# A change to a kernel

A Trainium2 kernel in Tile for eight cores. Each change is traced through the code before it is run; then its result is given, and at the end why.

## The inputs

From the reference program:

~~~python
kernel_name = 'mk_xattn_ffn_d1_seqx_r8_e41e6f'
~~~

The reference program's inputs, by name, type and shape, before any split over the cores:

~~~text
x: bfloat16 [32, 64, 256]
ctx_2048: bfloat16 [32, 64, 256]
L0_ffn_gate_kernel: bfloat16 [256, 8]
L0_ffn_w0_kernel: bfloat16 [8, 256, 512]
L0_ffn_w1_kernel: bfloat16 [8, 256, 512]
L0_ffn_wo_kernel: bfloat16 [8, 512, 256]
~~~

## The kernel

This version passes the check below.

~~~python
import numpy as np
from concourse import mybir, bass
ACT = mybir.ActivationFunctionType
ALU = mybir.AluOpType
AX = mybir.AxisListType
BF = mybir.dt.bfloat16
F32 = mybir.dt.float32
I32 = mybir.dt.int32
NE, D, M = 8, 256, 512
NT, NH, C = 2, 16, 64
NWARM = 6
SAFE = 60.0
def input_shard_spec():
    m = ("core_a", "core_b", "hbm")
    return {"x": (m, None, None), "ctx_2048": (m, None, None)}
def _consts():
    p = np.arange(128)
    ident = np.eye(128)
    tri = (p[:, None] < p[None, :]).astype(np.float32) - 256.0 * np.eye(128)
    hm = (p[:, None] // 8 == np.arange(NH)[None, :]).astype(np.float32)
    iota = np.broadcast_to(np.arange(C) - 256.0, (128, C))
    ones = np.full((128, 128), 1.0 / D)
    blk = (p[:, None] // 8 == p[None, :] // 8).astype(np.float32)
    low = np.broadcast_to(np.tril(np.ones((NE, NE)), -1).reshape(1, -1), (128, NE * NE))
    return hm, np.concatenate([ident, tri, iota, ones, blk, low], axis=1)
def kernel(tc, ins, outs):
    nc = tc.nc
    x, ctx = ins["x"], ins["ctx_2048"]
    gate, w0, w1, wo = (ins["L0_ffn_" + n + "_kernel"] for n in ("gate", "w0", "w1", "wo"))
    out = outs[0]
    import ml_dtypes
    hm_np, k_np = _consts()
    kd = nc.inline_tensor(k_np.astype(ml_dtypes.bfloat16), name="kconst")
    hd = nc.inline_tensor(hm_np.astype(np.float32), name="kheads")
    KW = k_np.shape[1]
    ENG = mybir.EngineType
    with tc.tile_pool(name="cst", bufs=1) as cst, tc.tile_pool(name="wts", bufs=1) as wts, \
            tc.tile_pool(name="act", bufs=1) as act, tc.tile_pool(name="pt", bufs=4) as ptp, \
            tc.tile_pool(name="ps", bufs=3, space=bass.MemoryType.PSUM) as ps, \
            tc.tile_pool(name="po", bufs=1, space=bass.MemoryType.PSUM) as po, \
            tc.tile_pool(name="pm", bufs=1, space=bass.MemoryType.PSUM) as pm:
        xs = act.tile([128, NT, 256], BF, name="xs")
        cs = act.tile([128, NT, 256], BF, name="cs")
        kc = cst.tile([128, KW], BF, name="kc")
        hm = cst.tile([128, NH], F32, name="hm")
        gb = wts.tile([128, 2, NE], BF, name="gb")
        xv = x[:, :, :].flatten_outer_dims().rearrange("(t p) d -> p t d", t=NT)
        cv = ctx[:, :, :].flatten_outer_dims().rearrange("(t p) d -> p t d", t=NT)
        nc.sync.dma_start(out=xs[:, 0], in_=xv[:, 0])
        nc.scalar.dma_start(out=cs[:], in_=cv)
        nc.sync.dma_start(out=hm[:], in_=hd[:, :])
        nc.sync.dma_start(out=xs[:, 1], in_=xv[:, 1])
        nc.sync.dma_start(out=kc[:], in_=kd[:, :])
        nc.sync.dma_start(out=gb[:], in_=gate[:, :].rearrange("(k p) e -> p k e", p=128))
        ident, tri = kc[:, 0:128], kc[:, 128:256]
        iota, ones, blk = kc[:, 256:256 + C], kc[:, 256 + C:384 + C], kc[:, 384 + C:512 + C]
        low = kc[:, 512 + C:512 + C + NE * NE].rearrange("p (a b) -> p a b", a=NE)
        w0s, w1s, wos = [], [], []
        wall = [wts.tile([128, NE * 1024], BF, name=f"wall{i}") for i in range(3)]
        for e in range(NE):
            a, b, c = (w[:, e * 1024:(e + 1) * 1024].rearrange("p (k m) -> p k m", k=k)
                       for w, k in zip(wall, (2, 2, 4)))
            nc.sync.dma_start(out=a, in_=w0[e].rearrange("(k p) m -> p k m", p=128))
            nc.sync.dma_start(out=b, in_=w1[e].rearrange("(k p) m -> p k m", p=128))
            nc.sync.dma_start(out=c, in_=wo[e].rearrange("(k p) d -> p k d", p=128))
            w0s.append(a), w1s.append(b), wos.append(c)
        warm = cst.tile([128, 512], BF, name="warm")
        e0 = cst.tile([128, 2], F32, name="e0")
        eps = cst.tile([128, 1], F32, name="eps")
        q = act.tile([128, NT, 256], BF, name="q")
        kma = [act.tile([128, NH * 256], BF, name=f"km{t}") for t in range(NT)]
        kms = [[kma[t][:, h * 256:(h + 1) * 256] for h in range(NH)] for t in range(NT)]
        vTa = act.tile([128, NT, 2, NH, 9], BF, name="vT")
        vT = [vTa[:, t] for t in range(NT)]
        xT = [act.tile([128, 2, 128], BF, name=f"xT{t}") for t in range(NT)]
        gh = wts.tile([128, 2, NE], BF, name="gh")
        gl = wts.tile([128, 2, NE], BF, name="gl")
        mv = [act.tile([128, 2], F32, name=f"mv{t}") for t in range(NT)]
        rs = [act.tile([128, 1], F32, name=f"rs{t}") for t in range(NT)]
        xg = [[act.tile([128, NE, C], BF, name=f"xg{t}{c}") for c in range(2)] for t in range(NT)]
        DT = [act.tile([128, 4, 128], BF, name=f"DT{t}") for t in range(NT)]
        mine = [act.tile([128, 256], BF, name=f"mine{t}") for t in range(3)]
        every = [act.tile([128, 8, 256], BF, name=f"every{t}") for t in range(3)]
        V, A, G, PE = nc.vector, nc.scalar, nc.gpsimd, nc.tensor
        def stats(src, dst, tag):
            st = act.tile([128, 6], F32, name="st" + tag)
            V.bn_stats(st[:], src)
            yield
            V.bn_aggr(dst, st[:])
        def rsqrt_steps(dst, var, tag):
            v = act.tile([128, 1], F32, name="v" + tag)
            y = act.tile([128, 1], F32, name="y" + tag)
            z = act.tile([128, 1], F32, name="z" + tag)
            a = act.tile([128, 1], F32, name="a" + tag)
            b = act.tile([128, 1], F32, name="b" + tag)
            V.tensor_scalar(v[:], var, 1e-5, 256.0, ALU.add, ALU.mult)
            yield
            V.tensor_scalar(y[:].bitcast(I32), v[:].bitcast(I32), -0.5, float(0x5F3759DF), ALU.mult, ALU.add)
            yield
            V.scalar_tensor_tensor(a[:], y[:], v[:], y[:], ALU.mult, ALU.mult)
            yield
            V.scalar_tensor_tensor(z[:], a[:], -3.0, y[:], ALU.add, ALU.mult)
            yield
            V.scalar_tensor_tensor(b[:], z[:], v[:], z[:], ALU.mult, ALU.mult)
            yield
            V.scalar_tensor_tensor(dst, b[:], -12.0, z[:], ALU.add, ALU.mult)
        def mkq(t):
            V.tensor_scalar(q[:, t], xs[:, t], mv[t][:, 0:1], rs[t][:], ALU.subtract, ALU.mult)
        def mkkm(t, h, eng=V):
            eng.tensor_scalar_mul(kms[t][h], cs[:, t, :], hm[:, h:h + 1])
        def mkT(src, tag):
            tp = (pm if tag == "m" else po).tile([128, NT, 2, 128], BF, name="tp", tag=tag)
            for t in range(NT):
                for c in range(2):
                    PE.transpose(tp[:, t, c, :], src[:, t, c * 128:(c + 1) * 128], ident)
            return tp
        def cpv(tp, t):
            V.tensor_copy(vT[t][:, :, :, 0:8], tp[:, t].rearrange("p c (h e) -> p c h e", e=8))
        def mkgate():
            gm = pm.tile([128, NE], F32, name="gm", tag="m")
            gf = wts.tile([128, 2, NE], F32, name="gf")
            for c in range(2):
                PE.matmul(gm[:], ones, gb[:, c, :], start=c == 0, stop=c == 1)
            V.tensor_tensor(gf[:], gb[:], gm[:].unsqueeze(1).broadcast_to([128, 2, NE]), ALU.subtract)
            V.tensor_copy(gh[:], gf[:])
            V.tensor_tensor(gl[:], gf[:], gh[:], ALU.subtract)
        class Chain:
            def __init__(self, t, ops):
                self.t, self.ops = t, ops
            def norm(self):
                t, ops = self.t, self.ops
                rc = act.tile([128, 2, NH], F32, name=f"rc{t}")
                on = act.tile([128, 2, NH, 8], BF, name=f"on{t}")
                V.reciprocal(rc[:], ops[:, :, :, 8])
                V.tensor_tensor(on[:], ops[:, :, :, 0:8],
                                rc[:].unsqueeze(3).broadcast_to([128, 2, NH, 8]), ALU.mult)
                self.onf = on[:].rearrange("p c h e -> p c (h e)")
            def resid(self):
                t = self.t
                tgt = pm.tile([128, 256], F32, name="xps", tag="m")
                for mc in range(2):
                    o = tgt[:, mc * 128:(mc + 1) * 128]
                    PE.matmul(o, xT[t][:, mc], ident, start=mc == 0, stop=False, skip_group_check=True)
                    PE.matmul(o, self.onf[:, mc], ident, start=False, stop=True, skip_group_check=True)
                self.x1 = tgt[:]
                if t == 0:
                    x1 = act.tile([128, 256], F32, name="x1")
                    V.tensor_copy(x1[:], tgt[:])
                    self.x1 = x1[:]
            def small(self, shape, dt, name):
                if self.t == 0:
                    return pm.tile(shape, dt, name=name, tag="m")
                return po.tile(shape, dt, name=name, tag="o")
            def logit(self):
                t = self.t
                self.lg = self.small([128, NE], F32, "lg")
                k = 0
                for src in (xT[t][:], self.onf):
                    for c in range(2):
                        for g in (gh, gl):
                            PE.matmul(self.lg[:], src[:, c, :], g[:, c, :], start=k == 0, stop=k == 7)
                            k += 1
            def top2(self):
                t = self.t
                self.L = act.tile([128, NE], F32, name=f"L{t}")
                self.mx = act.tile([128, 8], F32, name=f"mx{t}")
                self.mask = act.tile([128, NE], BF, name=f"mask{t}")
                self.mv2 = act.tile([128, 2], F32, name=f"mv2{t}")
                self.rs2 = act.tile([128, 1], F32, name=f"rs2{t}")
                sg = stats(self.x1, self.mv2[:], f"h{t}")
                next(sg)
                V.tensor_copy(self.L[:], self.lg[:])
                next(sg, None)
                V.max(self.mx[:], self.L[:])
                self.rq = rsqrt_steps(self.rs2[:], self.mv2[:, 1:2], f"h{t}")
                next(self.rq)
                V.tensor_scalar(self.mask[:], self.L[:], self.mx[:, 1:2], None, ALU.is_ge)
                next(self.rq)
            def rank(self):
                self.pp = self.small([128, NE], F32, "pp")
                PE.matmul(self.pp[:], tri, self.mask[:], start=True, stop=True)
            def onehot(self):
                t = self.t
                next(self.rq)
                self.Dm = act.tile([128, NE, C], BF, name=f"D{t}")
                V.scalar_tensor_tensor(self.Dm[:], iota.unsqueeze(1).broadcast_to([128, NE, C]), 0.0,
                                       self.pp[:].unsqueeze(2).broadcast_to([128, NE, C]),
                                       ALU.add, ALU.is_equal, accum_out=placed[:, t:t + 1])
                next(self.rq)
            def xhat(self):
                t = self.t
                next(self.rq)
                next(self.rq, None)
                self.xh = act.tile([128, 256], BF, name=f"xh{t}")
                V.tensor_scalar(self.xh[:], self.x1, self.mv2[:, 0:1], self.rs2[:], ALU.subtract, ALU.mult)
                self.dd = act.tile([128, 1], F32, name=f"dd{t}")
                V.scalar_tensor_tensor(self.dd[:], self.mx[:, 0:1], self.mx[:, 1:2], self.rs2[:],
                                       ALU.subtract, ALU.mult)
            def gather(self):
                t = self.t
                xps = []
                for c in range(2):
                    xp = ps.tile([128, NE, C], F32, name="xp", tag="s")
                    PE.matmul(xp[:].rearrange("p e s -> p (e s)"), self.xh[:, c * 128:(c + 1) * 128],
                              self.Dm[:].rearrange("p e s -> p (e s)"), start=True, stop=True)
                    if t == 0 or c == 1:
                        V.tensor_copy(xg[t][c][:], xp[:])
                    else:
                        A.copy(xg[t][c][:], xp[:])
            def weight(self):
                t = self.t
                th = act.tile([128, 1], F32, name=f"th{t}")
                A.activation(th[:], self.dd[:], ACT.Tanh, scale=0.5)
                self.th = th
            def weight2(self):
                t, th = self.t, self.th
                c2 = act.tile([128, 1], F32, name=f"c2{t}")
                cw = act.tile([128, NE], F32, name=f"cw{t}")
                G.tensor_scalar(c2[:], th[:], -0.5, 0.5, ALU.mult, ALU.add)
                G.tensor_scalar(cw[:], self.L[:], self.mx[:, 0:1], th[:], ALU.is_ge, ALU.mult)
                cwb = act.tile([128, NE], BF, name=f"cwb{t}")
                G.tensor_scalar(cwb[:], cw[:], c2[:], None, ALU.add)
                self.Dw = act.tile([128, NE, C], BF, name=f"Dw{t}")
                G.tensor_tensor(self.Dw[:], self.Dm[:], cwb[:].unsqueeze(2).broadcast_to([128, NE, C]), ALU.mult)
            def dtr(self):
                t = self.t
                pool, tag = (po, "o") if t == 0 else (pm, "m")
                dt_ = pool.tile([128, 4, 128], BF, name="dt_", tag=tag)
                for k in range(4):
                    PE.transpose(dt_[:, k], self.Dw[:, 2 * k:2 * k + 2, :].rearrange("p e s -> p (e s)"), ident)
                A.copy(DT[t][:], dt_[:])
        class Moe:
            def __init__(self, t):
                self.t = t
                self.hp, self.its = {}, {}
                self.ysb = [act.tile([128, 256], BF, name=f"ysb{t}{k}") for k in range(4)]
                self.acc = None
            def h(self, k, hs=(0, 1)):
                t = self.t
                hp = ps.tile([128, 2, 2, 2, 2, C], F32, name="hp", tag="s")
                for b in hs:
                    self.hp[k, b] = hp
                    for wi, ws in ((0, w0s), (1, w1s)):
                        for j in range(2):
                            e = 2 * k + j
                            for mm in range(2):
                                mc = 2 * b + mm
                                for c in range(2):
                                    PE.matmul(hp[:, wi, b, mm, j, :], ws[e][:, c, mc * 128:(mc + 1) * 128],
                                              xg[t][c][:, e, :], start=c == 0, stop=c == 1)
            def gs(self, k, hs=(0, 1)):
                si = ptp.tile([128, 2, 2, 2, C], BF, name="si")
                lo, hi = hs[0], hs[-1] + 1
                A.activation(si[:, lo:hi], self.hp[k, lo][:, 0, lo:hi], ACT.Silu)
                self.its[k, lo] = si
            def gm(self, k, hs=(0, 1)):
                lo, hi = hs[0], hs[-1] + 1
                it = ptp.tile([128, 2, 2, 2, C], BF, name="it")
                V.tensor_tensor(it[:, lo:hi], self.its[k, lo][:, lo:hi], self.hp[k, lo][:, 1, lo:hi], ALU.mult)
                for b in hs:
                    self.its[k, b] = it
            def g(self, k, hs=(0, 1)):
                self.gs(k, hs)
                self.gm(k, hs)
            def y(self, k, hs=(0, 1)):
                if hs[0] == 0:
                    self.yp = ps.tile([128, 256], F32, name="yp", tag="s")
                yp = self.yp[:]
                for b in hs:
                    for mm in range(2):
                        mc = 2 * b + mm
                        for j in range(2):
                            PE.matmul(yp[j * 64:(j + 1) * 64, :], self.its[k, b][:, b, mm, j, :],
                                      wos[2 * k + j][:, mc, :], start=mc == 0, stop=mc == 3)
                if hs[-1] == 1:
                    A.copy(self.ysb[k][:], yp)
            def parts(self):
                if self.t == 0:
                    return [(self.acc[0], slice(0, 128))]
                return [(self.acc[0], slice(0, 64)), (self.acc[1], slice(64, 128))]
            def base(self, onf):
                self.acc = [po.tile([128, 256], F32, name="acc", tag="o")]
                if self.t == 1:
                    self.acc.append(pm.tile([128, 256], F32, name="accb", tag="m"))
                for acc, p in self.parts():
                    PE.matmul(acc[p], ident[:, p], xs[:, self.t], start=True, stop=False, skip_group_check=True)
                for mc in range(2):
                    for acc, p in self.parts():
                        PE.matmul(acc[p, mc * 128:(mc + 1) * 128], onf[:, mc, p], ident,
                                  start=False, stop=False, skip_group_check=True)
            def s(self, k):
                for acc, p in self.parts():
                    PE.matmul(acc[p], DT[self.t][:, k, p], self.ysb[k][:], start=False, stop=k == 3,
                              skip_group_check=True)
            def fin(self):
                if self.t == 0:
                    V.tensor_copy(mine[0][:], self.acc[0][:])
                else:
                    A.copy(mine[2][64:128], self.acc[1][64:128])
                    V.tensor_copy(mine[1][0:64], self.acc[0][0:64])
        placed = act.tile([128, NT], F32, name="placed")
        ok = act.tile([128, 4], F32, name="ok")
        okp = act.tile([128, 1], BF, name="okp")
        peak = act.tile([128, 2, NT], F32, name="peak")
        bnd = act.tile([128, NT], F32, name="bnd")
        flag = act.tile([128, 1], I32, name="flag")
        def square(i, src):
            sq = act.tile([128, NT, 256], BF, name=f"sq{i}")
            V.tensor_tensor(sq[:], src[:], src[:], ALU.mult)
            return sq
        def bound(i, sq):
            nb = pm.tile([128, NT, 256], F32, name="nb", tag="m")
            PE.matmul(nb[:].rearrange("p t d -> p (t d)"), blk, sq[:].rearrange("p t d -> p (t d)"),
                      start=True, stop=True)
            V.tensor_reduce(peak[:, i], nb[:], AX.X, ALU.max)
        def verdict():
            G.tensor_tensor(bnd[:], peak[:, 0], peak[:, 1], ALU.mult)
            G.tensor_scalar(ok[:, 0:2], bnd[:], 8.0 * SAFE * SAFE, None, ALU.is_le)
            G.tensor_scalar(ok[:, 2:4], placed[:], 2.0, None, ALU.is_equal)
            G.tensor_tensor(ok[:, 0:2], ok[:, 0:2], ok[:, 2:4], ALU.mult)
            G.tensor_tensor(okp[:], ok[:, 0:1], ok[:, 1:2], ALU.mult)
        def raise_flag():
            fl = pm.tile([128, 1], F32, name="fl", tag="m")
            PE.matmul(fl[:], ones, okp[:], start=True, stop=True)
            V.tensor_scalar(flag[:], fl[:], 0.5, None, ALU.not_equal)
        def keepwarm(n):
            kw = ps.tile([128, 512], F32, name="kw", tag="s")
            for _ in range(n):
                PE.matmul(kw[:], warm[:, 0:128], warm[:], start=True, stop=True)
        def slow():
            with tc.tile_pool(name="sl", bufs=1) as sl:
                def T(shape, name, dt=F32):
                    return sl.tile(shape, dt, name="z" + name)
                sc = 8.0 ** -0.5
                o_all = T([128, NT, 2, NH * 9], "o")
                smx = T([128, 2 * NT], "mx")
                pr = T([128, 2 * NT, 2, 128], "pr", BF)
                pT = T([128, 2 * NT, 2, 128], "pT", BF)
                s_ps = ps.tile([128, 2 * NT, 256], F32, name="s_ps", tag="s")
                t_ps = ps.tile([128, 2 * NT, 2, 128], BF, name="t_ps", tag="s")
                a_ps = ps.tile([128, 2 * NT, 9], F32, name="a_ps", tag="s")
                with tc.For_i(0, NH, 1) as h:
                    for i in range(2 * NT):
                        t, mc = divmod(i, 2)
                        PE.matmul(s_ps[:, i], q[:, t, mc * 128:(mc + 1) * 128], kma[t][:, bass.ds(h * 256, 256)],
                                  start=True, stop=True)
                    V.tensor_reduce(smx[:], s_ps[:], AX.X, ALU.max)
                    V.tensor_scalar(smx[:], smx[:], -sc, None, ALU.mult)
                    for i in range(2 * NT):
                        A.activation(pr[:, i].rearrange("p c n -> p (c n)"), s_ps[:, i], ACT.Exp,
                                     bias=smx[:, i:i + 1], scale=sc)
                    for i in range(2 * NT):
                        for c in range(2):
                            PE.transpose(t_ps[:, i, c], pr[:, i, c], ident)
                    V.tensor_copy(pT[:], t_ps[:])
                    for i in range(2 * NT):
                        for c in range(2):
                            vv = vT[i // 2][:, c].rearrange("p h e -> p (h e)")
                            PE.matmul(a_ps[:, i], pT[:, i, c], vv[:, bass.ds(h * 9, 9)], start=c == 0, stop=c == 1)
                    V.tensor_copy(o_all[:].rearrange("p t m f -> p (t m) f")[:, :, bass.ds(h * 9, 9)], a_ps[:])
                rc = T([128, 2 * NT, NH], "rc")
                on = T([128, 2 * NT, NH, 8], "on", BF)
                ov_ = o_all[:].rearrange("p t m (h e) -> p (t m) h e", e=9)
                V.reciprocal(rc[:], ov_[:, :, :, 8])
                V.tensor_tensor(on[:], ov_[:, :, :, 0:8],
                                rc[:].unsqueeze(3).broadcast_to([128, 2 * NT, NH, 8]), ALU.mult)
                onf = on[:].rearrange("p (t c) h e -> p t c (h e)", c=2)
                x_ps = ps.tile([128, NT, 256], F32, name="x_ps", tag="s")
                l_ps = ps.tile([128, NT, NE], F32, name="l_ps", tag="s")
                for t in range(NT):
                    for mc in range(2):
                        o = x_ps[:, t, mc * 128:(mc + 1) * 128]
                        PE.matmul(o, xT[t][:, mc], ident, start=True, stop=False)
                        PE.matmul(o, onf[:, t, mc], ident, start=False, stop=True)
                    k = 0
                    for src in (xT[t][:], onf[:, t]):
                        for c in range(2):
                            for g in (gh, gl):
                                PE.matmul(l_ps[:, t], src[:, c, :], g[:, c, :], start=k == 0, stop=k == 7)
                                k += 1
                xx = T([128, NT, 256], "xx")
                L = T([128, NT, NE], "L")
                V.tensor_copy(xx[:], x_ps[:])
                V.tensor_copy(L[:], l_ps[:])
                smv, srs = T([128, NT, 2], "mv"), T([128, NT], "rs")
                xh = T([128, NT, 256], "xh", BF)
                for t in range(NT):
                    for _ in stats(xx[:, t], smv[:, t], f"z{t}"):
                        pass
                    for _ in rsqrt_steps(srs[:, t:t + 1], smv[:, t, 1:2], f"z{t}"):
                        pass
                    V.tensor_scalar(xh[:, t], xx[:, t], smv[:, t, 0:1], srs[:, t:t + 1], ALU.subtract, ALU.mult)
                gt, eq = T([128, NE, NE], "gt"), T([128, NE, NE], "eq")
                rank = T([128, NT, NE], "rk")
                for t in range(NT):
                    other = L[:, t].unsqueeze(1).broadcast_to([128, NE, NE])
                    this = L[:, t].unsqueeze(2).broadcast_to([128, NE, NE])
                    V.tensor_tensor(gt[:], other, this, ALU.is_gt)
                    V.tensor_tensor(eq[:], other, this, ALU.is_equal)
                    V.tensor_tensor(eq[:], eq[:], low, ALU.mult)
                    V.tensor_tensor(gt[:], gt[:], eq[:], ALU.add)
                    V.tensor_reduce(rank[:, t], gt[:], AX.X, ALU.add)
                sel = [T([128, NT, NE], f"sel{r}") for r in range(2)]
                val = [T([128, NT], f"val{r}") for r in range(2)]
                tmp = T([128, NT, NE], "tmp")
                for r in range(2):
                    V.tensor_scalar(sel[r][:], rank[:], float(r), None, ALU.is_equal)
                    V.tensor_tensor(tmp[:], sel[r][:], L[:], ALU.mult)
                    V.tensor_reduce(val[r][:], tmp[:], AX.X, ALU.add)
                dd, cw = T([128, NT], "dd"), T([128, NT, NE], "cw")
                V.tensor_tensor(dd[:], val[0][:], val[1][:], ALU.subtract)
                V.tensor_tensor(dd[:], dd[:], srs[:], ALU.mult)
                A.activation(dd[:], dd[:], ACT.Tanh, scale=0.5)
                V.tensor_scalar(val[0][:], dd[:], 0.5, 0.5, ALU.mult, ALU.add)
                V.tensor_scalar(val[1][:], dd[:], -0.5, 0.5, ALU.mult, ALU.add)
                for r in range(2):
                    V.tensor_tensor(sel[r][:], sel[r][:], val[r][:].unsqueeze(2).broadcast_to([128, NT, NE]), ALU.mult)
                V.tensor_tensor(cw[:], sel[0][:], sel[1][:], ALU.add)
                xh_ps = ps.tile([128, 2, NT, 128], BF, name="xh_ps", tag="s")
                for t in range(NT):
                    for c in range(2):
                        PE.transpose(xh_ps[:, c, t], xh[:, t, c * 128:(c + 1) * 128], ident)
                xhT = T([128, 2, 256], "xT", BF)
                V.tensor_copy(xhT[:], xh_ps[:].rearrange("p c t k -> p c (t k)"))
                hp = [ps.tile([128, 2, 2, 256], F32, name=f"shp{b}", tag="s") for b in range(2)]
                y_ps = ps.tile([128, NT, 256], F32, name="y_ps", tag="s")
                si, it = T([128, 2, 256], "si", BF), T([128, 4, 256], "it", BF)
                with tc.For_i(0, NE, 1) as e:
                    for b in range(2):
                        for wi in range(2):
                            for mm in range(2):
                                for c in range(2):
                                    off = c * M + (2 * b + mm) * 128
                                    PE.matmul(hp[b][:, wi, mm], wall[wi][:, bass.ds(e * 1024 + off, 128)], xhT[:, c],
                                              start=c == 0, stop=c == 1)
                        A.activation(si[:], hp[b][:, 0], ACT.Silu)
                        V.tensor_tensor(it[:, 2 * b:2 * b + 2], si[:], hp[b][:, 1], ALU.mult)
                    for t in range(NT):
                        for mc in range(4):
                            PE.matmul(y_ps[:, t], it[:, mc, t * 128:(t + 1) * 128],
                                      wall[2][:, bass.ds(e * 1024 + mc * D, D)], start=mc == 0, stop=mc == 3)
                    for t in range(NT):
                        V.scalar_tensor_tensor(xx[:, t], y_ps[:, t], cw[:, t, bass.ds(e, 1)], xx[:, t],
                                               ALU.mult, ALU.add)
                V.tensor_copy(mine[0][:], xx[:, 0])
                V.tensor_copy(xs[:, 1], xx[:, 1])
                for z in (ch1.onf, xg[1][0][:], xg[1][1][:], DT[1][:], m1.ysb[0][:], m1.its[1, 0][:]):
                    G.memset(z, 0.0)
        ops_t, pts = {}, {}
        def S(i):
            t, g = divmod(i, 8)
            sp = ps.tile([128, 2, 2, 256], F32, name="sp", tag="s")
            for j in range(2):
                h = 2 * g + j
                for c in range(2):
                    PE.matmul(sp[:, j, c, :], kms[t][h][:, c * 128:(c + 1) * 128], q[:, t, :],
                              start=True, stop=True)
            pt = ptp.tile([128, 2, 2, 256], BF, name="pt")
            A.activation(pt[:], sp[:], ACT.Exp, scale=8.0 ** -0.5)
            pts[i] = pt
        def AV(i):
            t, g = divmod(i, 8)
            if g == 0:
                ops_t[t] = po.tile([128, 2, NH, 9], F32, name="ops", tag="o")
            for j in range(2):
                h = 2 * g + j
                for mc in range(2):
                    for c in range(2):
                        PE.matmul(ops_t[t][:, mc, h, :], pts[i][:, j, c, mc * 128:(mc + 1) * 128],
                                  vT[t][:, c, h, :], start=c == 0, stop=c == 1)
        with tc.collective(replica_groups=[list(range(8))], shared_outs=[e[:] for e in every], sems=3) as cc:
            with tc.manual_schedule(engines={ENG.PE, ENG.Activation, ENG.DVE}):
                V.memset(warm[:], 0.0)
                V.memset(e0[:], 1.0)
                V.memset(eps[:], 1e-5)
                G.memset(vTa[:], 1.0)
                A.activation(e0[:, 0:1], e0[:, 1:2], ACT.Sqrt)
                wp = pm.tile([128, 512], F32, name="wp", tag="m")
                for i in range(NWARM):
                    PE.matmul(wp[:], warm[:, 0:128], warm[:], start=True, stop=True)
                s0 = stats(xs[:, 0], mv[0][:], "q0")
                next(s0), next(s0, None)
                A.activation(rs[0][:], mv[0][:, 1:2], ACT.Sqrt, bias=eps[:])
                A.activation(e0[:, 0:1], e0[:, 1:2], ACT.Exp)
                tv = mkT(cs, "m")
                tx = mkT(xs, "o")
                mkkm(0, 0)
                V.reciprocal(rs[0][:], rs[0][:])
                mkkm(0, 1)
                mkq(0)
                s1 = stats(xs[:, 1], mv[1][:], "q1")
                mkkm(0, 2), mkkm(0, 3)
                cpv(tv, 0)
                for h in range(8, 16):
                    mkkm(1, h, G)
                S(0)
                S(1)
                V.tensor_copy(xT[0][:], tx[:, 0])
                V.tensor_copy(xT[1][:], tx[:, 1])
                next(s1)
                mkkm(0, 4)
                next(s1, None)
                mkkm(0, 5)
                cpv(tv, 1)
                r1 = rsqrt_steps(rs[1][:], mv[1][:, 1:2], "q1")
                for h in range(6, 16):
                    mkkm(0, h)
                    next(r1, None)
                mkq(1)
                sk = square(0, cs)
                sq = square(1, q)
                for i in range(2, 5):
                    S(i)
                    AV(i - 2)
                mkgate()
                for h in range(4):
                    mkkm(1, h)
                S(5)
                AV(3)
                bound(0, sk)
                for h in range(4, 8):
                    mkkm(1, h)
                S(6)
                AV(4)
                S(7)
                AV(5)
                bound(1, sq)
                for i in range(8, 10):
                    S(i)
                    AV(i - 2)
                ch0 = Chain(0, ops_t[0])
                m0, m1 = Moe(0), Moe(1)
                ch0.norm()
                S(10)
                AV(8)
                ch0.resid()
                S(11)
                AV(9)
                ch0.logit()
                ch0.top2()
                S(12)
                AV(10)
                ch0.rank()
                ch0.onehot()
                ch0.xhat()
                S(13)
                AV(11)
                S(14)
                AV(12)
                ch0.weight()
                ch0.weight2()
                S(15)
                AV(13)
                ch0.gather()
                AV(14)
                A.activation(e0[:, 0:1], e0[:, 1:2], ACT.Silu)
                keepwarm(3)
                AV(15)
                ch1 = Chain(1, ops_t[1])
                ch1.norm()
                m0.h(0)
                ch1.resid()
                ch1.logit()
                m0.gs(0)
                m0.h(1)
                ch1.top2()
                m0.gm(0)
                ch1.rank()
                m0.gs(1)
                m0.h(2)
                ch1.onehot()
                m0.gm(1)
                m0.y(0)
                m0.y(1)
                m0.gs(2)
                ch1.xhat()
                verdict()
                ch0.dtr()
                m0.h(3)
                m0.gm(2)
                ch1.gather()
                m0.gs(3)
                m0.base(ch0.onf)
                m0.s(0)
                m0.s(1)
                m0.y(2)
                m0.gm(3)
                ch1.weight()
                ch1.weight2()
                m1.h(0)
                m1.g(0)
                m1.h(1)
                raise_flag()
                m0.y(3)
                m1.y(0)
                m0.s(2)
                m1.g(1)
                ch1.dtr()
                m0.s(3)
                m0.fin()
                bad = nc.values_load(flag[0:1, 0:1])
                with tc.If(bad != 0, preferred_fallthrough_block=False):
                    slow()
                m1.h(2)
                m1.base(ch1.onf)
                m1.s(0)
                m1.g(2)
                m1.y(1)
                m1.h(3, [0])
                m1.g(3, [0])
                m1.h(3, [1])
                m1.g(3, [1])
                m1.s(1)
                m1.y(2)
                m1.y(3, [0])
                m1.y(3, [1])
                m1.s(2)
                m1.s(3)
                m1.fin()
            ov = out[:, :, :].flatten_outer_dims().rearrange("(r t p) d -> p t r d", t=NT, p=128)
            parts = ((0, slice(0, 128)), (1, slice(0, 64)), (1, slice(64, 128)))
            for i, (t, p) in enumerate(parts):
                cc.remote_dma_broadcast_einops(every[i][p], mine[i][p], remote_sem=cc.sems[i],
                                               repeat="R P F -> S P R F")
            for i, (t, p) in enumerate(parts):
                cc.wait_inc(cc.sems[i], 16, acquire=[every[i][p]])
                (nc.scalar if i == 2 else nc.sync).dma_start(out=ov[p, t], in_=every[i][p])
~~~

## The check

Each version is built for the chip and then run in the instruction-level simulator with its race detector on. The run must end, and the outputs must be finite and agree with the reference within bounds. A version can fail by a data race, a semaphore race, a deadlock, NaN or inf, wrong values, a read of memory that it has not written, or a refusal by the build. The simulator fills memory that was never written with NaN and refuses most reads of bytes that still belong to an earlier tile. Tile gives a tile its slot at its first write; tiles of one tag take their slots in the order in which the code first writes them, while other ready work may be reordered; a deadlock over slots is found when the kernel is built. The race detector takes semaphore waits and drains, with what follows from them, as order. Queue order serves between TensorE's matmuls and transposes, except in the row-tile case below; on another engine it does not order a compute instruction's write after an earlier compute instruction's read, whatever the distance. It also counts as data races, when nothing orders them, two engines on one PSUM bank and 32-partition quadrant, reads included; two matmuls from different row tiles of one tiling mode into one bank and quadrant; and two Pool instructions in which different Q7 cores both read or both write the same 16 partitions, the cores being counted from each operand's start partition. A wait on an engine's compute instruction covers its earlier compute instructions. Most reads of SBUF or PSUM bytes last written under another tensor's name are refused, padding included.

## Change 1, to the kernel above

~~~diff
--- before.py
+++ after.py
@@ -294,7 +294,7 @@
                               skip_group_check=True)
             def fin(self):
                 if self.t == 0:
-                    V.tensor_copy(mine[0][:], self.acc[0][:])
+                    A.copy(mine[0][:], self.acc[0][:])
                 else:
                     A.copy(mine[2][64:128], self.acc[1][64:128])
                     V.tensor_copy(mine[1][0:64], self.acc[0][0:64])
@@ -442,10 +442,12 @@
                     for t in range(NT):
                         V.scalar_tensor_tensor(xx[:, t], y_ps[:, t], cw[:, t, bass.ds(e, 1)], xx[:, t],
                                                ALU.mult, ALU.add)
+                A.activation(e0[:, 0:1], e0[:, 1:2], ACT.Silu)
                 V.tensor_copy(mine[0][:], xx[:, 0])
                 V.tensor_copy(xs[:, 1], xx[:, 1])
                 for z in (ch1.onf, xg[1][0][:], xg[1][1][:], DT[1][:], m1.ysb[0][:], m1.its[1, 0][:]):
                     G.memset(z, 0.0)
+                V.memset(m1.hp[2, 0][:], 0.0)
         ops_t, pts = {}, {}
         def S(i):
             t, g = divmod(i, 8)
@@ -594,14 +596,14 @@
                 m0.y(3)
                 m1.y(0)
                 m0.s(2)
+                m0.s(3)
                 m1.g(1)
+                m0.fin()
                 ch1.dtr()
-                m0.s(3)
-                m0.fin()
+                m1.h(2)
                 bad = nc.values_load(flag[0:1, 0:1])
                 with tc.If(bad != 0, preferred_fallthrough_block=False):
                     slow()
-                m1.h(2)
                 m1.base(ch1.onf)
                 m1.s(0)
                 m1.g(2)
~~~

### Trace

1. The diff, in order.
   - `fin` for t == 0: the copy of `acc[0]` (PSUM, pool `po`) into `mine[0]` moves from VectorE to ScalarE.
   - `slow()` gains `A.activation(e0[:, 0:1], e0[:, 1:2], ACT.Silu)` after the expert loop. It touches SBUF `e0`.
   - `slow()` gains `V.memset(m1.hp[2, 0][:], 0.0)` at its end. It touches a PSUM tile of pool `ps`, tag "s".
   - `m0.s(3)` moves ahead of `m1.g(1)`, and `m0.fin()` ahead of `ch1.dtr()`. They touch `acc` in `po` and `dt_` in `pm`.
   - `m1.h(2)` moves from after the If to before `values_load`. It touches tag "s".

2. Is the new `fin` copy legal and ordered? ScalarE may read fp32 PSUM and write bf16 SBUF. The source is complete after `m0.s(3)`, whose matmuls carry `stop=k == 3`. `m0.s(3)` reads `ysb[3]`, which `A.copy(self.ysb[k][:], yp)` in the earlier `m0.y(3)` writes. It also reads `DT[0]`, written in `ch0.dtr()`. Tile derives these semaphores. In the bad branch VectorE rewrites `mine[0]`, a tracked write after write, and the later broadcast reads the result. No fault here.

3. Does the new order of `m0.fin` and `ch1.dtr` cross in a slot? `ch1.dtr` takes `pm` tag "m" because `pool, tag = (po, "o") if t == 0 else (pm, "m")`. `m0.acc` sits in `po` tag "o", and the next "o" tile is `m1.base`'s `acc`, written after `fin`. The previous "m" tile is `fl`, read by `raise_flag`'s `tensor_scalar` before that point. On ScalarE the order is Silu of `m1.gs(1)`, the `fin` copy, then the `DT[1]` copy; no cycle arises.

4. The Silu on `e0`: both columns come from `V.memset(e0[:], 1.0)`, and column 1 is never overwritten. The activation sets the table after the branch's Exp and Tanh. The operands are written and finite.

5. Space in PSUM. `sp` and `hp` are `[128,2,2,256]` and `[128,2,2,2,2,64]` fp32: 1024 × 4 = 4096 bytes, two banks. Three slots make six banks; `po` and `pm` add one each, eight in all. A fourth "s" slot does not exist.

6. `m1.h(2)` itself: which slot does it get? The "s" tiles before it are `m1.hp` for 0 and 1, `yp` of `m0.y(3)` and `yp` of `m1.y(0)`. Each has its last reader before the If: `m1.g(0)`, `m1.g(1)`, and two `A.copy` calls to `ysb`. The first matmul of `h(2)` therefore gets a slot, and `xg[1]` is already written by `ch1.gather()`.

7. When is that slot returned? Its readers are `A.activation(si[:, lo:hi], self.hp[k, lo][:, 0, lo:hi], ACT.Silu)` and the multiply in `gm`, called by `m1.g(2)` after the If. The new memset at the end of `slow()` is another accessor. A tile's release depends on all accessors, so `hp` for 2 stays live through the whole of `slow()`. Two "s" slots remain inside it.

8. Do two suffice in `slow()`? Before the head loop the code makes `s_ps`, `t_ps` and `a_ps`, all tag "s". `s_ps` is 4 × 256 × 4 = 4096 bytes. In trip h = 0 the matmuls write `s_ps` (slot one), the transposes write `t_ps` (slot two), then `PE.matmul(a_ps[:, i], ...)` needs a third. Trips h = 8 and h = 15 use the same three tiles. They are accessed in every trip; unless `s_ps` or `t_ps` is returned inside a trip, `a_ps` gets no slot, and the loop cannot finish without `a_ps`. The remaining slot is held until after the memset and `m1.g(2)`, both later. That would be a cycle.

9. Could `s_ps` be returned inside a trip after its Exp reads? The printed lines do not show where a loop-used tile's release is placed. Its next trip writes it again. The expert loop shows the same demand: `shp0`, `shp1` and `y_ps` are all accessed in each of 8 trips, three tiles against two slots.

10. The memset otherwise: VectorE writes 4-byte PSUM legally and zeroes the `hp` that was computed from the rejected `xg`. Its values would be sound if the branch could be scheduled.

11. Weighing: the moved copy, `s(3)` and Silu close. The slot demand is four tiles of tag "s" against `bufs=3`, independent of `bad`'s value, since the branch is scheduled at build. The forecast is a slot deadlock found when the kernel is built, with the placement of releases inside loops as the only remaining doubt.

Verdict before the run: it deadlocks (chance of passing: 17 in 100).

### Result

The version deadlocked.

~~~text
concourse.bass_interp.DeadlockException: Deadlock detected!
Tile s_ps_1022 (needed by I-1025, BassTileLoopBlock from kernel.py::342) is waiting for a slot of tag 's' of pool 'ps' (bufs=3); only 1 of that tag's slots is held (by hp_974), but this control-flow block can't start until as many are free as its body uses.
If the tiles on a line above must be live at the same time, raise bufs= for their tag or give some of them another tag.
Core 0 deadlocked waiting for tile slot s_ps_1022 (space=PSUM, bytes=524288, tag=Some("s_ps_107")) in instruction I-1025
Core 0, ins I-1067, InstReciprocal from kernel.py::364 deadlocked waiting for instruction I-1064, InstTensorCopy from kernel.py::360 to complete in instruction I-1067
Core 0, ins I-1067, InstReciprocal from kernel.py::364 deadlocked waiting for instruction I-1025, BassTileLoopBlock from kernel.py::342 to start in instruction I-1067
Core 0, ins I-1068, InstTensorTensor from kernel.py::365 deadlocked waiting for instruction I-1064, InstTensorCopy from kernel.py::360 to complete in instruction I-1068
Core 0, ins I-1068, InstTensorTensor from kernel.py::365 deadlocked waiting for instruction I-1067, InstReciprocal from kernel.py::364 to complete in instruction I-1068
Core 0, ins I-1071, InstMatmult from kernel.py::373 deadlocked waiting for instruction I-1025, BassTileLoopBlock from kernel.py::342 to start in instruction I-1071
Core 0, ins I-1071, InstMatmult from kernel.py::373 deadlocked waiting for instruction I-1056, InstMatmult from kernel.py::359 to start in instruction I-1071
Core 0, ins I-1072, InstMatmult from kernel.py::374 deadlocked waiting for instruction I-1068, InstTensorTensor from kernel.py::365 to complete in instruction I-1072
Core 0, ins I-1072, InstMatmult from kernel.py::374 deadlocked waiting for instruction I-1071, InstMatmult from kernel.py::373 to start in instruction I-1072
[cut]
~~~

## Trying a fix

Steps 7 to 9 found this fault: `hp_974` is `m1.h(2)`'s tile, holding one of `bufs=3`, and `s_ps_1022` waits because loop block I-1025 needs three. The expert loop repeats it. One-bank `a_ps` and `y_ps` fit `po`, free after `m0.fin()`.

~~~diff
--- before.py
+++ after.py
@@ -339,5 +339,5 @@
                 s_ps = ps.tile([128, 2 * NT, 256], F32, name="s_ps", tag="s")
                 t_ps = ps.tile([128, 2 * NT, 2, 128], BF, name="t_ps", tag="s")
-                a_ps = ps.tile([128, 2 * NT, 9], F32, name="a_ps", tag="s")
+                a_ps = po.tile([128, 2 * NT, 9], F32, name="a_ps", tag="o")
                 with tc.For_i(0, NH, 1) as h:
                     for i in range(2 * NT):
@@ -424,5 +424,5 @@
                 V.tensor_copy(xhT[:], xh_ps[:].rearrange("p c t k -> p c (t k)"))
                 hp = [ps.tile([128, 2, 2, 256], F32, name=f"shp{b}", tag="s") for b in range(2)]
-                y_ps = ps.tile([128, NT, 256], F32, name="y_ps", tag="s")
+                y_ps = po.tile([128, NT, 256], F32, name="y_ps", tag="o")
                 si, it = T([128, 2, 256], "si", BF), T([128, 4, 256], "it", BF)
                 with tc.For_i(0, NE, 1) as e:
~~~

Each loop then needs two "s" slots and one "o" slot, which is what remains beside `hp`. `a_ps` takes 144 bytes and `y_ps` 2048, so `po` stays at one bank and PSUM at eight. `a_ps` ends before `y_ps` starts, and `m1.base` follows the branch. The remaining risk is a fault hidden behind the deadlock, such as the six-dimensional `memset` of `hp` or its use across the If; a pass is likely. Chance of passing: 82 in 100.

The patched version passed the check.

The run confirms that with both tiles in `po` the build completes and the simulated outputs pass; it does not show that the `y_ps` hunk was needed, as no run tested it alone, and the patched version was not run on a chip. The patch cures the fault for the check and keeps the whole change. It gives up the free "o" slot during the branch. By the same count the `pm` tag "m" slot, free once `ch1.dtr()` is copied out, was another place; no run tried it.

## Why change 1 failed

The deciding rule comes from the message: a loop block "can't start until as many are free as its body uses". A tile written before the If whose readers stay after it is released by work that stands behind the loop, so where the loop needs its slot the wait cannot end. In the passing kernel `m1.h(2)` stood after the If, which left all the slots of tag "s" to the loops of `slow()`.

On a chip. The build stops while the instructions are being ordered, so no program exists and nothing reaches a chip.

The trace in hindsight. Steps 6 to 8 decided it, and their conclusion holds; one detail of step 8 does not.

Step 9's open doubt, whether `s_ps` might be returned inside a trip, does not matter: the loop block cannot start until all the slots its body uses are free. Step 8's tile-by-tile account, in which `s_ps` and `t_ps` get slots and `a_ps` fails, is false about the moment: the loop block never starts, and the message names `s_ps` as the waiting tile, before any trip. Step 9's expert-loop shortage was not reached; the patched version removes it.

To carry over. When a tile's first write moves ahead of a conditional block that also accesses it and its readers stay after it, add its slot to the number of same-tag tiles each loop inside that block uses, and compare the sum with `bufs`.
